# A change to a kernel

A Trainium2 kernel in raw Bass. Each change is traced through the code before it is run; then its result is given, and at the end why.

## The inputs

The reference program's inputs, by name, type and shape:

~~~text
L0_attn_a_x: float32 [16, 256, 128]
L0_attn_a_Wq: float32 [128, 128]
L0_attn_a_bq: float32 [128]
L0_attn_a_Wk: float32 [128, 128]
L0_attn_a_bk: float32 [128]
L0_attn_a_Wv: float32 [128, 128]
L0_attn_a_bv: float32 [128]
L0_attn_a_Wo: float32 [128, 128]
L0_attn_a_bo: float32 [128]
L0_attn_a_rw: float32 [16, 8, 64]
L0_attn_b_Wq: float32 [128, 128]
L0_attn_b_bq: float32 [128]
L0_attn_b_Wk: float32 [128, 128]
L0_attn_b_bk: float32 [128]
L0_attn_b_Wv: float32 [128, 128]
L0_attn_b_bv: float32 [128]
L0_attn_b_Wo: float32 [128, 128]
L0_attn_b_bo: float32 [128]
L0_ffn_wqkv: float32 [2, 128, 1536]
L0_ffn_q_scale: float32 [2, 64]
L0_ffn_k_scale: float32 [2, 64]
L0_ffn_wo: float32 [2, 512, 128]
L0_ffn_ln_g: float32 [2, 128]
L0_ffn_ln_b: float32 [2, 128]
L0_ffn_w1: float32 [2, 128, 682]
L0_ffn_b1: float32 [2, 682]
L0_ffn_w2: float32 [2, 341, 128]
L0_ffn_b2: float32 [2, 128]
~~~

## The kernel

This version passes the check below. Parts that the changes do not touch are left out, as marked.

~~~python
from contextlib import ExitStack, contextmanager
import numpy as np
import concourse.bass as bass
from concourse import mybir
F32 = mybir.dt.float32
F32R = mybir.dt.float32r
BF16 = mybir.dt.bfloat16
ACT = mybir.ActivationFunctionType
ALU = mybir.AluOpType
AX = mybir.AxisListType
P = 128
SEQS, SEQ, DIM = 16, 256, 128
TOK = SEQS * SEQ
PAIR = 2 * SEQ
PAIRS = TOK // PAIR
DEPTH = 2
HEADS, DH, WINDOW = 8, 64, 64
INNER = HEADS * DH
# ... lines 19 to 26 left out
def rotary_tables():
# ... lines 28 to 32 left out
    scale = base[None] ** ((t - SEQ // 2) / (WINDOW // 2))[:, None]
    two = lambda a: np.concatenate([a, a], 1)
    cos, sin, scale = two(np.cos(ang)), two(np.sin(ang)), two(scale)
    sign = np.where(np.arange(DH) < DH // 2, -1.0, 1.0)[None]
    qk_scale = 8.0
    tabs = np.stack([cos * scale * qk_scale, sign * sin * scale * qk_scale, cos / scale, sign * sin / scale], 1)
# ... lines 39 to 56 left out
def load_block(nc, K):
    with nc.Block() as block:
        @block.sync
        def _(sp):
            sp.dma_start(K.ident[:], K.d["c_ident"]).then_inc(K.s.const_in, 16)
            sp.dma_start(K.tok[:], K.d["L0_attn_a_x"].rearrange("b (u p) c -> p (b u) c", p=P)).then_inc(K.s.x_in, 16)
            sp.dma_start(K.rsum[:, 0, 0, 0:2 * P], K.d["c_mask"]).then_inc(K.s.const_in, 16)
            sp.dma_start(K.mean_w[:], K.d["c_mean"]).then_inc(K.s.const_in, 16)
            sp.dma_start(K.cent_w[:], K.d["c_cent"]).then_inc(K.s.const_in, 16)
            sp.wait_ge(K.s.const_in, 16 * 4)
        @block.gpsimd
        def _(pool):
            pool.memset(K.eps[:], EPS_LN)
            pool.memset(K.ssb[:], SS_BIAS)
            pool.memset(K.mhalf[:], -0.5)
            pool.memset(K.rsb[:], float(20.0 * np.log(2.0)))
        @block.tensor
        def _(pe):
            pe.wait_ge(K.s.const_in, 16 * 4)
            pe.wait_ge(K.s.x_in, 16)
            for j in range(PAIRS):
                if j >= 2:
                    pe.wait_ge(K.s.xt_out, j - 1)
                for q in range(4):
                    mm = pe.transpose(K.proj[j % 2][:, q * P:(q + 1) * P], K.tok[:, 4 * j + q, :], K.ident[:])
                mm.then_inc(K.s.xt_done, 1)
        @block.vector
        def _(dve):
            dve.wait_ge(K.s.const_in, 16 * 4)
            dve.tensor_copy(K.mask[:], K.rsum[:, 0, 0, 0:2 * P])
            dve.tensor_copy(K.identb[:], K.ident[:])
            for j in range(PAIRS):
                dve.wait_ge(K.s.xt_done, j + 1)
                dve.tensor_copy(K.X[:, j * PAIR:(j + 1) * PAIR], K.proj[j % 2][:]).then_inc(K.s.xt_out, 1)
def store_block(nc, K):
    with nc.Block() as block:
        @block.vector
        def _(dve):
            for j in range(PAIRS):
                sl = slice(j * PAIR, (j + 1) * PAIR)
                dve.tensor_tensor(K.X[:, sl], K.X[:, sl], K.Y[:, sl], ALU.add).then_inc(K.s.fin_sum, 1)
            for j in range(PAIRS):
                dve.wait_ge(K.s.fin_t, j + 1)
                dve.tensor_copy(K.tok[:, 4 * j:4 * j + 4, :], K.proj[j % 2][:].rearrange("p (q c) -> p q c", c=P)).then_inc(K.s.fin_out, 1)
        @block.tensor
        def _(pe):
            for j in range(PAIRS):
                pe.wait_ge(K.s.fin_sum, j + 1)
                if j >= 2:
                    pe.wait_ge(K.s.fin_out, j - 1)
                for q in range(4):
                    t0 = j * PAIR + q * P
                    mm = pe.transpose(K.proj[j % 2][:, q * P:(q + 1) * P], K.X[:, t0:t0 + P], K.ident[:])
                mm.then_inc(K.s.fin_t, 1)
        @block.sync
        def _(sp):
            out = K.out.rearrange("b (u p) c -> p (b u) c", p=P)
            for j in range(PAIRS):
# ... lines 115 to 138 stand in the diff
                if add_y:
                    pe.wait_ge(S.ln_add, p + 1)
                if p >= 4:
                    pe.wait_ge(S.ln_nrm, PAIRS * n + p - 3)
                pe.matmul(cent[p % 4][:], K.cent_w[:], K.X[:, pair(p)], start=True, stop=True).then_inc(S.ln_cent, 1)
            def variance(p):
                pe.wait_ge(S.ln_sq, PAIRS * n + p + 1)
                if p >= 2:
                    pe.wait_ge(S.ln_log, PAIRS * n + p - 1)
                pe.matmul(var[p % 2][:], K.mean_w[:], K.lnq[:, p % 2], start=True, stop=True).then_inc(S.ln_var, 1)
            centre(0)
            centre(1)
            for p in range(PAIRS):
                if p + 2 < PAIRS:
                    centre(p + 2)
                variance(p)
        @block.scalar
        def _(act):
            act.preload_act_table_set("natural_log_exp_and_others")
            def square(p):
                act.wait_ge(S.ln_cent, PAIRS * n + p + 1)
                if p >= 2:
                    act.wait_ge(S.ln_var, PAIRS * n + p - 1)
                act.activation(K.lnq[:, p % 2], cent[p % 4][:], ACT.Square).then_inc(S.ln_sq, 1)
            def inverse_root(p):
                act.wait_ge(S.ln_var, PAIRS * n + p + 1)
                act.activation(K.lnl[:, p % 2], var[p % 2][:], ACT.Ln, bias=K.eps[:]).then_inc(S.ln_log, 1)
                act.wait_ge(S.ln_log, PAIRS * n + p + 1)
                if p >= 2:
                    act.wait_ge(S.ln_nrm, PAIRS * n + p - 1)
                act.activation(K.lnr[:, p % 2], K.lnl[:, p % 2], ACT.Exp, scale=-0.5).then_inc(S.ln_rstd, 1)
            square(0)
            for p in range(PAIRS):
                if p + 1 < PAIRS:
                    square(p + 1)
                inverse_root(p)
        @block.vector
        def _(dve):
            for p in range(PAIRS):
                m = K.split_n * PAIRS + p
                dve.wait_ge(S.ln_rstd, PAIRS * n + p + 1)
                if split and p >= 2:
                    dve.wait_ge(S.ln_lo, m - 1)
                out = K.lnf[:, p % 2] if split else K.Y[:, pair(p)]
                dve.tensor_tensor(out, cent[p % 4][:], K.lnr[:, p % 2], ALU.mult).then_inc(S.ln_nrm, 1)
                if split:
                    dve.wait_ge(S.ln_nrm, PAIRS * n + p + 1)
# ... lines 186 to 213 stand in the diff
    sp.dma_start(K.stage1[:], d["L0_ffn_w1"][l]).then_inc(S.wm_in, 16)
    sp.dma_start(K.w2[:, 0:2, :], d["L0_ffn_w2"][l, 0:2 * P].rearrange("(c p) n -> p c n", p=P)).then_inc(S.wm_in, 16)
    sp.dma_start(K.w2[0:HID - 2 * P, 2, :], d["L0_ffn_w2"][l, 2 * P:HID]).then_inc(S.wm_in, 16)
# ... lines 217 to 222 left out
def split_mlp_weights(pool, K, n):
    S = K.s
# ... lines 225 to 227 left out
    pool.tensor_tensor(K.w1_lo, K.stage1[:], K.w1_hi.bitcast(F32), ALU.subtract)
TILES = 4 * PAIRS
LEAD = 5
FIRST, LAST = -LEAD - 1, TILES + 2
tokens = lambda t: slice(t * P, (t + 1) * P)
# ... lines 233 to 237 left out
def load_shifted(sp, K, n, q):
    S, b = K.s, q % 2
    src = K.Y[:, q * PAIR:(q + 1) * PAIR]
    if q >= 2:
        sp.wait_ge(S.f_lo, PAIRS * n + q - 1)
    sp.dma_start(K.hs[0:64, b], src[0:64]).then_inc((S.f_h0, S.f_h1)[b], 16)
    sp.dma_start(K.hs[64:128, b].rearrange("p (s t) -> p s t", s=2)[:, :, 1:SEQ],
                 src[64:128].rearrange("p (s t) -> p s t", s=2)[:, :, 0:SEQ - 1]).then_inc((S.f_h0, S.f_h1)[b], 16)
def split_product(pe, K, bank, q, t, w):
    b = q % 2
    pe.matmul(bank, K.hhi[:, b, tokens(t)], K.wqkv_hi[:, w], start=True, stop=False)
    pe.matmul(bank, K.hhi[:, b, tokens(t)], K.wqkv_lo[:, w], start=False, stop=False)
    return pe.matmul(bank, K.hlo[:, b, tokens(t)], K.wqkv_hi[:, w], start=False, stop=True)
def query_key(pe, K, n, j, banks):
    S = K.s
# ... lines 253 to 260 left out
    S = K.s
# ... lines 262 to 265 left out
def times_cos(dve, K, n, j, w, banks):
    S, t, r = K.s, j % 4, j % 2
# ... lines 268 to 270 left out
    return dve.tensor_tensor(heads(K.m1[:, r, w]), heads(banks[w][:]),
                             K.tab[:, t % 2, 2 * w].unsqueeze(1).broadcast_to([P, HEADS, DH]), ALU.mult)
def times_sin(dve, K, n, j, w, banks):
    S, t, r = K.s, j % 4, j % 2
# ... lines 275 to 277 left out
    return dve.tensor_tensor(halves(K.m2[:, r, w]), halves(banks[w][:])[:, :, ::-1],
                             K.tab[:, t % 2, 2 * w + 1].rearrange("p (a d) -> p a d", a=2).unsqueeze(1).broadcast_to(
                                 [P, HEADS, 2, DH // 2]), ALU.mult)
def norms(dve, K, n, j):
    S = K.s
    dve.wait_ge(S.f_sq, 2 * TILES * n + 2 * j + 2)
    dve.tensor_reduce(K.ss16[:], K.sq.rearrange("p w (h d) -> p (w h) d", d=DH), AX.X, ALU.add).then_inc(S.f_ss, 1)
# ... lines 285 to 289 left out
    S = K.s
# ... lines 291 to 295 left out
def high_parts(dve, K, n, q):
    S = K.s
    dve.wait_ge((S.f_h0, S.f_h1)[q % 2], 16 * PAIRS * n + 32 * (q // 2 + 1))
    if q >= 2:
        dve.wait_ge(S.f_v, TILES * n + 4 * (q - 1))
    dve.tensor_copy(K.hhi[:, q % 2], K.hs[:, q % 2]).then_inc(S.f_hi, 1)
def squares(act, K, n, j, banks):
    S = K.s
    for w in range(2):
# ... lines 305 to 307 left out
        act.activation(K.sq[:, w], banks[w][:], ACT.Square).then_inc(S.f_sq, 1)
def keep_values(act, K, n, m, bank):
    S = K.s
# ... lines 311 to 316 left out
    S = K.s
# ... lines 318 to 323 left out
    S, r = K.s, j % 2
# ... lines 325 to 329 left out
def scale(pool, K, n, j):
    S, r = K.s, j % 2
    for w in (1, 0):
        pool.wait_ge(S.f_sum, 2 * TILES * n + 2 * j + w + 1)
        pool.wait_ge(S.f_rn, TILES * n + j + 1)
        pool.tensor_tensor(heads(K.sm[:, r, w]), heads(K.sm[:, r, w]),
                           K.rnt[:, r, w * HEADS:(w + 1) * HEADS].unsqueeze(2).broadcast_to([P, HEADS, DH]),
                           ALU.mult).then_inc(S.f_scl, 1)
def low_parts(pool, K, n, q):
    S = K.s
    pool.wait_ge(S.f_hi, PAIRS * n + q + 1)
    pool.tensor_tensor(K.hlo[:, q % 2], K.hs[:, q % 2], K.hhi[:, q % 2].bitcast(F32), ALU.subtract).then_inc(S.f_lo, 1)
def attention_block(nc, K, n):
# ... lines 343 to 348 stand in the diff
            def middle_values(q):
                b = q % 2
                for s in range(2):
                    sp.wait_ge(S.f_ve, TILES * n + 4 * q + 2 * s + 2)
# ... lines 353 to 360 stand in the diff
                    load_shifted(sp, K, n, q + 2)
# ... lines 362 to 368 stand in the diff
                    pe.wait_ge(S.f_ve, TILES * n + m)
                split_product(pe, K, K.ob[:], m // 4, m % 4, 2).then_inc(S.f_v, 1)
# ... lines 371 to 376 stand in the diff
                for e in range(2):
                    if i >= 1:
                        pe.wait_ge(S.f_ex, 2 * TILES * n + 2 * (i - 1) + e + 1)
                    pe.matmul(K.sc[e][:].rearrange("p (s k) -> p s k", s=2), K.identb[:],
                              K.mask[:].unsqueeze(1).broadcast_to([P, 2, 2 * P]), start=True, stop=False)
                for s in range(2):
                    for w in (1, 0, 3, 2):
                        first = s * SEQ + max(0, w - 1) * WINDOW
                        keys = slice(first, s * SEQ + (w + 1) * WINDOW)
                        rows = slice(s * SEQ + w * WINDOW, s * SEQ + (w + 1) * WINDOW)
                        at = s * SEQ + w // 2 * P
                        for e in range(2):
                            r = slice(e * DH, (e + 1) * DH)
                            mm = pe.matmul(K.sc[e][w % 2 * 64:w % 2 * 64 + 64, at:at + keys.stop - keys.start],
# ... lines 391 to 400 left out
            def attend(i):
# ... lines 402 to 410 left out
                for s in range(2):
                    for k, (q0, q1) in enumerate(((0, P), (P, P + 64), (P + 64, SEQ))):
                        for e in range(2):
                            hc = slice((2 * c + e) * DH, (2 * c + e + 1) * DH)
                            blk = 2 * s + min(k, 1)
                            q = slice(0, P) if k == 0 else slice((k - 1) * 64, k * 64)
                            mm = pe.matmul(K.ob[e * DH:(e + 1) * DH, s * SEQ + q0:s * SEQ + q1],
                                           K.v[:, b, 3 * s + k, hc], K.ptb[:, r, e, blk, q], start=True, stop=True)
# ... lines 419 to 425 left out
            def project(i):
                p, c = divmod(i, 4)
                pe.wait_ge(S.f_ot, TILES * n + i + 1)
# ... lines 429 to 434 stand in the diff
                if 0 <= i < TILES:
                    scores(i)
                if 0 <= i + 3 < TILES:
# ... lines 438 to 442 left out
                if 0 <= i + LEAD - 1 < TILES:
                    turn_tile(i, i + LEAD - 1, 1)
                if 1 <= i <= TILES:
# ... lines 446 to 451 stand in the diff
                for e in range(2):
                    dve.wait_ge(S.f_sc, 2 * TILES * n + 2 * i + e + 1)
                    dve.tensor_reduce(K.nmax[:, e], blocks(K.sc[e][:]), AX.X, ALU.max, negate=True).then_inc(S.f_mx, 1)
            def keep_probabilities(i):
                dve.wait_ge(S.f_pt, 2 * TILES * n + 2 * i + 1)
                if i >= 2:
                    dve.wait_ge(S.f_pv, TILES * n + i - 1)
                dve.tensor_copy(K.ptb[:, i % 2, 0], blocks(pt[0][:])).then_inc(S.f_p0, 1)
# ... lines 460 to 469 stand in the diff
                    times_sin(dve, K, n, j, 0, K.proj)
                if 0 <= i < TILES:
# ... lines 472 to 480 left out
                    inverses(i)
                if 0 <= j - 1 < TILES:
# ... lines 483 to 490 stand in the diff
        def _(act):
            act.preload_act_table_set("natural_log_exp_and_others")
            def exponentials(i):
                r = i % 2
                for e in range(2):
# ... lines 496 to 498 left out
                    for k in range(4):
                        ins = act.activation(K.prob[:, r, e, k], K.sc[e][:, tokens(k)], ACT.Exp,
                                             bias=K.nmax[:, e, k:k + 1], accum_out=K.den[:, r, e, k:k + 1])
                    ins.then_inc(S.f_ex, 1)
            def keep_probabilities(i):
# ... lines 504 to 506 left out
                act.copy(K.ptb[:, i % 2, 1], blocks(pt[1][:])).then_inc(S.f_p1, 1)
            def keep_output(i):
# ... lines 509 to 511 left out
                act.copy(K.ot[:, i % 4], K.ob[:]).then_inc(S.f_ot, 1)
            def inverse_norms(j):
                act.wait_ge(S.f_cl, TILES * n + j + 1)
                act.activation(K.lss[:], K.ssc[:], ACT.Ln, scale=SS_SCALE, bias=K.ssb[:]).then_inc(S.f_ln, 1)
                act.wait_ge(S.f_ln, logarithms(n, j))
# ... lines 517 to 526 stand in the diff
                    keep_probabilities(i - 1)
                if 0 <= i < TILES:
                    exponentials(i)
# ... lines 530 to 536 left out
        def _(pool):
            def normalise(i):
                r = i % 2
                for e in range(2):
# ... lines 541 to 546 stand in the diff
                    normalise(i - 1)
                if 0 <= j - 1 < TILES:
                    scale(pool, K, n, j - 1)
                if i % 4 == 1 and 1 <= i and i // 4 + 2 < PAIRS:
# ... lines 551 to 558 stand in the diff
def mlp_block(nc, K, n):
    S = K.s
    NM = len(HID_CHUNKS)
    UPS = NM * PAIRS
    cent = (K.pt[0], K.pt[1], K.sc[0], K.sc[1])
    var = (K.ss, K.ob)
    pair = lambda p: slice(p * PAIR, (p + 1) * PAIR)
    with nc.Block() as block:
        @block.sync
        def _(sp):
            for k, (p0, p1) in enumerate(SHIFTS):
                c0, c1 = p0 * PAIR, p1 * PAIR
                sp.dma_start(K.shifted[0:64, c0:c1], K.Y[0:64, c0:c1]).then_inc(S.g_h[k], 16)
                sp.dma_start(K.shifted[64:128, c0:c1].rearrange("p (s t) -> p s t", t=SEQ)[:, :, 1:SEQ],
                             K.Y[64:128, c0:c1].rearrange("p (s t) -> p s t", t=SEQ)[:, :, 0:SEQ - 1]).then_inc(S.g_h[k], 16)
            if (n + 1) % DEPTH:
                load_attention_weights(sp, K, n + 1)
                for q in range(2):
                    sp.wait_ge(S.ff_y, PAIRS * n + q + 1)
                    load_shifted(sp, K, n + 1, q)
        @block.gpsimd
        def _(pool):
# ... lines 581 to 588 stand in the diff
                    sums(pool, K, n + 1, j)
                    pool.wait_ge(S.f_cl, TILES * (n + 1) + j + 1)
                    pool.tensor_tensor(K.rnt[:, j % 2], K.ssc[:], K.mhalf[:].broadcast_to([P, 2 * HEADS]), ALU.pow).then_inc(S.f_rn, 1)
                    if j < LEAD - 1:
                        scale(pool, K, n + 1, j)
        @block.tensor
        def _(pe):
            def centre(p):
                for k, (p0, p1) in enumerate(SHIFTS):
                    if p == p0:
                        pe.wait_ge(S.g_h[k], 32 * n + 32)
                if p == 0:
                    pe.wait_ge(S.g_z, n + 1)
                if p >= 4:
                    pe.wait_ge(S.g_t, PAIRS * n + p - 3)
                pe.matmul(cent[p % 4][:], K.cent_w[:], K.shifted[:, pair(p)], start=True, stop=True).then_inc(S.g_ct, 1)
            def variance(p):
                pe.wait_ge(S.g_sq, PAIRS * n + p + 1)
                if p >= 2:
                    pe.wait_ge(S.g_ln, PAIRS * n + p - 1)
                pe.matmul(var[p % 2][:], K.mean_w[:], K.lnq[:, p % 2], start=True, stop=True).then_inc(S.g_var, 1)
            def up(x):
# ... lines 611 to 615 left out
                for side in (1, 0):
                    bank = (K.proj if side else K.sc)[x % 2]
# ... lines 618 to 635 left out
            centre(0)
            centre(1)
            for p in range(PAIRS):
                if p + 2 < PAIRS:
                    centre(p + 2)
                variance(p)
            def early(x):
# ... lines 643 to 652 stand in the diff
                    if s == 2:
                        pe.wait_ge(S.f_ve, TILES * (n + 1) + 3)
                    else:
                        pe.wait_ge(S.f_tq, TILES * (n + 1) + s - 2)
                    transposes(pe, K, n + 1, s - 2, 1, K.ss)
                if 2 <= s < LEAD + 1 and r == 2:
                    pe.wait_ge(S.f_tk, TILES * (n + 1) + s - 1)
                    transposes(pe, K, n + 1, s - 2, 0, K.ss)
            for x in range(UPS):
# ... lines 662 to 664 left out
                if (n + 1) % DEPTH:
                    early(x)
            down(UPS - 1)
            if (n + 1) % DEPTH:
                early(UPS)
        @block.scalar
        def _(act):
            act.preload_act_table_set("natural_log_exp_and_others")
            def square(p):
                act.wait_ge(S.g_ct, PAIRS * n + p + 1)
                if p >= 2:
                    act.wait_ge(S.g_var, PAIRS * n + p - 1)
                act.activation(K.lnq[:, p % 2], cent[p % 4][:], ACT.Square).then_inc(S.g_sq, 1)
            def inverse_root(p):
                act.wait_ge(S.g_var, PAIRS * n + p + 1)
                act.activation(K.lnl[:, p % 2], var[p % 2][:], ACT.Ln, bias=K.eps[:]).then_inc(S.g_ln, 1)
                act.wait_ge(S.g_ln, PAIRS * n + p + 1)
                if p >= 2:
                    act.wait_ge(S.g_t, PAIRS * n + p - 1)
                act.activation(K.lnr[:, p % 2], K.lnl[:, p % 2], ACT.Exp, scale=-0.5).then_inc(S.g_rs, 1)
            def gelu(x):
# ... lines 686 to 690 left out
                act.activation(K.gl[0:hn, x % 2], K.proj[x % 2][0:hn, :], ACT.Gelu,
                               bias=K.colb[0:hn, 2 * m + 1:2 * m + 2]).then_inc(S.gl, 1)
            square(0)
            for p in range(PAIRS):
                if p + 1 < PAIRS:
                    square(p + 1)
                inverse_root(p)
            act.preload_act_table_set("gelu_and_others")
            for x in range(UPS + 1):
                if x < UPS:
                    gelu(x)
                if (n + 1) % DEPTH:
# ... lines 703 to 705 left out
                    if x in (11, 12, 13):
                        keep_values(act, K, n + 1, x - 11, K.ss)
                    if r == 2 and 2 <= s < LEAD + 1:
                        keep_queries(act, K, n + 1, s - 2, K.ss)
        @block.vector
        def _(dve):
            def normal(p):
                dve.wait_ge(S.g_rs, PAIRS * n + p + 1)
                dve.scalar_tensor_tensor(K.normed[:, pair(p)], cent[p % 4][:], K.colp[:, 0:1], K.lnr[:, p % 2],
                                         ALU.mult, ALU.mult).then_inc(S.g_t, 1)
            def split(p):
# ... lines 717 to 720 left out
                dve.tensor_scalar(K.ghi[:, b], K.normed[:, pair(p)], K.colp[:, 1:2], None, ALU.add).then_inc(S.g_hi, 1)
                dve.wait_ge(S.g_hi, PAIRS * n + p + 1)
                dve.scalar_tensor_tensor(K.glo[:, b], K.normed[:, pair(p)], K.colp[:, 1:2], K.ghi[:, b].bitcast(F32),
                                         ALU.add, ALU.subtract).then_inc(S.g_lo, 1)
            def gate(x):
# ... lines 726 to 731 left out
                dve.scalar_tensor_tensor(K.u[0:hn, x % 2], K.sc[x % 2][0:hn, :], K.colb[0:hn, 2 * m:2 * m + 1],
                                         K.gl[0:hn, x % 2], ALU.add, ALU.mult).then_inc(S.u, 1)
            def residual(p):
                dve.wait_ge(S.dn, UPS * n + NM * (p + 1))
                dve.scalar_tensor_tensor(K.Y[:, pair(p)], K.ob[:], K.colp[:, 2:3], K.Y[:, pair(p)], ALU.add, ALU.add).then_inc(S.ff_y, 1)
# ... lines 737 to 770 left out
def linear_attention_block(nc, K, A):
    S = K.s
# ... lines 773 to 775 left out
    with nc.Block() as block:
        @block.gpsimd
        def _(pool):
            pool.memset(A.bd[:], 0.0).then_inc(S.a_zero, 1)
            pool.memset(A.k2[:], 0.0)
            pool.memset(A.v[:], 1.0)
            pool.memset(A.eps[:], A_EPS)
        @block.sync
        def _(sp):
            for k, name in enumerate(("Wq", "Wk", "Wv", "Wo")):
                sp.dma_start(A.w[:, k], d["L0_attn_a_" + name]).then_inc(S.a_in, 16)
            for k, name in enumerate(("bq", "bk", "bo")):
                sp.dma_start(A.b[:, k:k + 1], d["L0_attn_a_" + name].rearrange("(p o) -> p o", o=1)).then_inc(S.a_in, 16)
            sp.dma_start(A.bv[:], d["L0_attn_a_bv"].partition_broadcast(P)).then_inc(S.a_in, 16)
            sp.dma_start(A.hm[:], d["c_hm"]).then_inc(S.a_in, 16)
            sp.wait_ge(S.a_zero, 1)
            for h in range(A_HEADS):
                sp.dma_start(A.bd[h * A_DK:(h + 1) * A_DK, h % 4 * A_F:(h % 4 + 1) * A_F], d["L0_attn_a_rw"][h]).then_inc(S.a_in, 16)
        @block.vector
        def _(dve):
            dve.wait_ge(S.a_in, 16 * (9 + A_HEADS))
            dve.tensor_copy(A.w_hi[:], A.w[:, 0:3]).then_inc(S.a_whi, 1)
            dve.wait_ge(S.a_whi, 1)
            dve.tensor_tensor(A.w_lo[:], A.w[:, 0:3], A.w_hi[:].bitcast(F32), ALU.subtract)
    with nc.Block() as block:
        @block.tensor
        def _(pe):
# ... lines 803 to 907 left out
        def _(act):
            act.preload_act_table_set("natural_log_exp_and_others")
            def keep(g, w):
# ... lines 911 to 913 left out
                act.activation((A.q, A.k)[w][:, g % 2], proj[:], ACT.Identity, bias=A.b[:, w:w + 1]).then_inc(S.a_qk, 1)
# ... lines 915 to 923 left out
            def inverse(g):
                act.wait_ge(S.a_o, 2 * g + 2)
                act.activation(A.lnd[:], den[:], ACT.Ln, bias=A.eps[:]).then_inc(S.a_ln, 1)
# ... lines 927 to 929 left out
                act.activation(A.rd[:], A.lnd[:], ACT.Exp, scale=-1.0).then_inc(S.a_rd, 1)
# ... lines 931 to 948 left out
        def _(pool):
            for g in range(PAIRS):
                for x in range(4):
                    a, jp = divmod(x, 2)
                    for kk in range(2):
                        j = 2 * jp + kk
                        part = A.kp[:, 2 * a:2 * a + 2, j * 256:(j + 1) * 256]
                        pool.wait_ge(S.a_kr, 8 * g + 2 * x + kk + 1)
                        pool.tensor_tensor(part, part, A.eps[:].unsqueeze(2).broadcast_to([P, 2, 256]), ALU.add).then_inc(S.a_ke, 1)
        @block.vector
        def _(dve):
# ... lines 960 to 986 left out
            def divide(g):
# ... lines 988 to 990 left out
                dve.tensor_tensor(A.on[:], num[:], A.rd[:], ALU.mult).then_inc(S.a_on, 1)
            def residual(g):
                sl = slice(g * PAIR, (g + 1) * PAIR)
                dve.wait_ge(S.a_w, g + 1)
                dve.scalar_tensor_tensor(K.X[:, sl], num[:], A.b[:, 2:3], K.X[:, sl], ALU.add, ALU.add).then_inc(S.a_x, 1)
# ... lines 996 to 1027 left out
def column_attention_block(nc, K, B):
    S = K.s
# ... lines 1030 to 1033 left out
    with nc.Block() as block:
        @block.gpsimd
        def _(pool):
            pool.memset(B.rd[:], 0.0)
            pool.memset(B.ks[:].bitcast(F32), 0.0)
        @block.sync
        def _(sp):
            for k, name in enumerate(("Wq", "Wk", "Wv", "Wo")):
                sp.dma_start(B.w[:, k], d["L0_attn_b_" + name]).then_inc(S.b_in, 16)
            for k, name in enumerate(("bq", "bk")):
                for x in range(B_DH):
                    sp.dma_start(B.b[x * B_G:(x + 1) * B_G, k:k + 1],
                                 d["L0_attn_b_" + name].rearrange("(g x o) -> x g o", x=B_DH, o=1)[x], allow_slow_non_contiguous=True).then_inc(S.b_in, 16)
            for k, name in enumerate(("bv", "bo")):
                sp.dma_start(B.b[:, 2 + k:3 + k], d["L0_attn_b_" + name].rearrange("(p o) -> p o", o=1)).then_inc(S.b_in, 16)
            sp.dma_start(B.sel[:], d["c_sel"]).then_inc(S.b_in, 16)
            sp.dma_start(B.dm[:], d["c_dm"]).then_inc(S.b_in, 16)
        @block.vector
        def _(dve):
            dve.wait_ge(S.b_in, 16 * 24)
            by_x = lambda w: w.rearrange("p j (x g) -> p j x g", g=B_G)
            by_g = lambda w: w.rearrange("p j (g x) -> p j x g", x=B_DH)
            dve.tensor_copy(by_x(B.w_hi[:, 0:2]), by_g(B.w[:, 0:2])).then_inc(S.b_whi, 1)
            dve.tensor_copy(B.w_hi[:, 2], B.w[:, 2]).then_inc(S.b_whi, 1)
            dve.tensor_scalar(B.bs[:], B.b[:, 0:2], B_SCALE, None, ALU.mult)
            dve.wait_ge(S.b_whi, 2)
            dve.tensor_tensor(by_x(B.w_lo[:, 0:2]), by_g(B.w[:, 0:2]), by_x(B.w_hi[:, 0:2].bitcast(F32)), ALU.subtract)
            dve.tensor_tensor(B.w_lo[:, 2], B.w[:, 2], B.w_hi[:, 2].bitcast(F32), ALU.subtract)
    bank = lambda g, j: score_banks[j] if g == 0 else K.ob
    with nc.Block() as block:
        @block.sync
        def _(sp):
# ... lines 1066 to 1093 left out
        def _(pool):
            def parts(g):
                for j in range(2):
# ... lines 1097 to 1101 left out
                    pool.tensor_tensor(B.lo[:, j], B.full[:, j], B.hi[:, j].bitcast(F32), ALU.subtract).then_inc(S.b_lo, 1)
# ... lines 1103 to 1119 left out
        def _(pe):
# ... lines 1121 to 1193 left out
        def _(dve):
            def keep(g, j):
                dve.wait_ge(S.b_proj, 3 * g + j + 1)
                if j == 2:
                    dve.tensor_scalar(K.Y[:, g * PAIR:(g + 1) * PAIR], bank(g, j)[:], B.b[:, 2:3], None, ALU.add).then_inc(S.b_full, 1)
# ... lines 1199 to 1201 left out
                dve.tensor_scalar(B.full[:, j], bank(g, j)[:], B_SCALE, B.bs[:, j:j + 1], ALU.mult, ALU.add).then_inc(S.b_full, 1)
            def maxima(q, G, h):
                for n, c in enumerate(B_HALVES[h]):
                    dve.wait_ge(S.b_sc, 16 * q + 4 * G + 2 * h + n + 1)
                    dve.tensor_reduce(B.nm[:, 4 * (G % 2) + c], score_banks[c][:].rearrange("p (b a) -> p b a", b=2),
                                      AX.X, ALU.max, negate=True).then_inc(S.b_mx, 1)
# ... lines 1208 to 1218 left out
            def widen(q):
# ... lines 1220 to 1222 left out
                for ah in range(2):
                    src = K.pt[0][:, ah * P:(ah + 1) * P].rearrange("p (c k) -> p c k", k=32)[:, :, 0:4]
                    ins = dve.tensor_tensor(B.z[:, ah].rearrange("p (c k t) -> p c k t", c=4, k=4),
                                            src.unsqueeze(3).broadcast_to([P, 4, 4, B_T]),
                                            B.dm[:].unsqueeze(1).unsqueeze(1).broadcast_to([P, 4, 4, B_T]), ALU.mult)
                ins.then_inc(S.b_z, 1)
            def weigh(q):
# ... lines 1230 to 1233 left out
                dve.tensor_tensor(B.o[:], K.pt[0][:, SEQ:2 * SEQ], K.Y[:, q * SEQ:(q + 1) * SEQ], ALU.mult).then_inc(S.b_o, 1)
            def residual(q):
                sl = slice(q * SEQ, (q + 1) * SEQ)
                dve.wait_ge(S.b_wo, q + 1)
                dve.scalar_tensor_tensor(K.X[:, sl], K.pt[0][:, 0:SEQ], B.b[:, 3:4], K.X[:, sl], ALU.add, ALU.add).then_inc(S.b_x, 1)
# ... lines 1239 to 1263 left out
        def _(act):
            act.preload_act_table_set("exp_and_others")
            for q in range(SEQS):
                for G in range(4):
                    for h in range(2):
                        for n, c in enumerate(B_HALVES[h]):
# ... lines 1270 to 1273 left out
                            for bt in range(2):
                                act.activation(B.E[:, slot, bt], score_banks[c][:, bt * SEQ:(bt + 1) * SEQ], ACT.Exp,
                                               bias=B.nm[:, slot, bt:bt + 1], accum_out=B.dn[:, slot, bt:bt + 1]).then_inc(S.b_ex, 1)
class Semaphores:
    def __init__(self, new):
# ... lines 1279 to 1286 left out
        self.ln_cent = new("ln_cent")
        self.ln_sq = new("ln_sq")
        self.ln_var = new("ln_var")
        self.ln_log = new("ln_log")
        self.ln_rstd = new("ln_rstd")
        self.ln_nrm = new("ln_nrm")
        self.ln_hi = new("ln_hi")
# ... lines 1294 to 1303 stand in the diff
        self.f_lo = new("f_lo")
        self.f_q = new("f_q")
        self.f_sq = new("f_sq")
# ... lines 1307 to 1394 left out
def ffn(nc, K, rep):
    with ExitStack() as ctx:
        def sb(name, shape, dt=F32):
            return ctx.enter_context(nc.sbuf_tensor(f"ffn{rep}_" + name, shape, dt))
        K.wqkv_hi = sb("wqkv_hi", [P, 3, INNER], F32R)
        K.wqkv_lo = sb("wqkv_lo", [P, 3, INNER], F32R)
        K.w1_hi = sb("w1_hi", [P, 6 * P], F32R)[:, 0:2 * HID]
        K.w1_lo = sb("w1_lo", [P, 6 * P], F32R)[:, 0:2 * HID]
        K.wo = sb("wo", [P, CHUNKS, P])
        K.w2 = sb("w2", [P, 3, P])
        K.colb = sb("colb", [P, 6])
        K.cols = sb("cols", [P, 4, DH])
        K.tab = sb("tab", [P, 2, 4, DH])
        K.hhi = sb("hhi", [P, 2, PAIR], F32R)
        K.hlo = sb("hlo", [P, 2, PAIR], F32R)
        K.v = sb("v", [P, 2, 6, INNER])
        K.ss16 = sb("ss16", [P, 2 * HEADS])
        K.ssc = sb("ssc", [P, 2 * HEADS])
        K.lss = sb("lss", [P, 2 * HEADS])
        K.rnt = sb("rnt", [P, 2, 2 * HEADS])
        K.nmax = sb("nmax", [P, 2, 4])
        K.den = sb("den", [P, 2, 2, 4])
        K.rden = sb("rden", [P, 2, 2, 4])
        K.prob = sb("prob", [P, 2, 2, 4, P])
        K.ptb = sb("ptb", [P, 2, 2, 4, P])
        K.ot = sb("ot", [P, CHUNKS, PAIR])
        K.m1, K.m2, K.sm = K.pa, K.pb, K.rsum
        K.sq, K.hs = K.rn[:, 0], K.rn[:, 1]
        K.qT = sb("qT", [P, 2, CHUNKS, PAIR])
        K.kT = sb("kT", [P, 2, CHUNKS, PAIR])
        K.normed, K.shifted = (x[:].rearrange("p b c t -> p (b c t)") for x in (K.qT, K.kT))
        K.stage = K.v[:].rearrange("p a b c -> p (a b c)")
        K.rot = K.stage[:, 3 * INNER:4 * INNER].rearrange("p (a b d) -> p a b d", a=2, b=4)
# ... lines 1428 to 1436 stand in the diff
def linear_attention(nc, K):
    with ExitStack() as ctx:
        def sb(name, shape, dt=F32):
            return ctx.enter_context(nc.sbuf_tensor("linear_" + name, shape, dt))
        A = Bag()
        A.w = sb("w", [P, 4, P])
        A.b = sb("b", [P, 3])
        A.eps = sb("eps", [P, 1])
# ... lines 1445 to 1449 left out
        A.q = sb("q", [P, 2, PAIR])
        A.k = sb("k", [P, 2, PAIR])
        A.v = sb("v", [P, 2, 4, A_M, 32])
        A.kp = sb("kp", [P, 4, A_HEADS * A_F])
        A.qp = sb("qp", [P, 2, A_M, PAIR])
        A.kvs = sb("kvs", [P, PAIR])
        A.k2 = sb("k2", [P, 2, 2, A_M, 32])
        A.lnd = sb("lnd", [P, PAIR])
        A.rd = sb("rd", [P, PAIR])
        A.on = sb("on", [P, PAIR])
        linear_attention_block(nc, K, A)
def column_attention(nc, K):
    with ExitStack() as ctx:
# ... lines 1463 to 1470 left out
        B.full = sb("full", [P, 2, PAIR])
        B.hi = sb("hi", [P, 2, PAIR], F32R)
        B.lo = sb("lo", [P, 2, PAIR], F32R)
# ... lines 1474 to 1488 left out
def split_parts(nc, K, stage):
    with nc.sbuf_tensor(stage + "_HI", [P, TOK], F32R) as K.HI, nc.sbuf_tensor(stage + "_LO", [P, TOK], F32R) as K.LO:
        yield
def build(nc, d, out):
    with ExitStack() as ctx:
        K = Bag()
        K.d, K.out = d, out
        K.s = Semaphores(lambda name: ctx.enter_context(nc.semaphore(name)))
# ... lines 1497 to 1500 left out
        K.X = sb("X", [P, TOK])
        K.Y = sb("Y", [P, TOK])
        K.tok = K.Y[:].rearrange("p (j c) -> p j c", c=P)
        K.ident = sb("ident", [P, P])
        K.identb = sb("identb", [P, P], BF16)
        K.mask = sb("mask", [P, 2 * P], BF16)
        K.mean_w = sb("mean_w", [P, P])
        K.cent_w = sb("cent_w", [P, P])
        K.eps = sb("eps", [P, 1])
        K.ssb = sb("ssb", [P, 1])
        K.mhalf = sb("mhalf", [P, 1])
        K.rsb = sb("rsb", [P, 1])
        K.colp = sb("colp", [P, 3])
        K.rn = sb("rn", [P, 2, 2, PAIR])
        K.pa = sb("pa", [P, 2, 2, PAIR])
        K.pb = sb("pb", [P, 2, 2, PAIR])
        K.rsum = sb("rsum", [P, 2, 2, PAIR])
        K.lnq, K.lnl, K.lnr, K.lnf = K.pb[:, 0], K.pb[:, 1], K.rsum[:, 0], K.rsum[:, 1]
        K.proj = [ps("proj0"), ps("proj1")]
        K.sc = [ps("sc0"), ps("sc1")]
        K.pt = [ps("pt0"), ps("pt1")]
        K.ss, K.ob = ps("ss"), ps("ob")
# ... lines 1523 to 1545 left out
~~~

## The check

Each version is built for the chip and then run in the instruction-level simulator with its race detector on. The run must end, and the outputs must be finite and agree with the reference within bounds. A version can fail by a data race, a semaphore race, a deadlock, NaN or inf, wrong values, a read of memory that it has not written, or a refusal by the build. The simulator fills memory that was never written with NaN and refuses most reads of bytes that still belong to an earlier tile. The race detector takes semaphore waits and drains, with what follows from them, as order. Queue order serves between TensorE's matmuls and transposes, except in the row-tile case below; on another engine it does not order a compute instruction's write after an earlier compute instruction's read, whatever the distance. It also counts as data races, when nothing orders them, two engines on one PSUM bank and 32-partition quadrant, reads included; two matmuls from different row tiles of one tiling mode into one bank and quadrant; and two Pool instructions in which different Q7 cores both read or both write the same 16 partitions, the cores being counted from each operand's start partition. A wait on an engine's compute instruction covers its earlier compute instructions. Most reads of SBUF or PSUM bytes last written under another tensor's name are refused, padding included.

## Change 1, to the kernel above

~~~diff
--- before.py
+++ after.py
@@ -115,24 +115,17 @@
                 sp.wait_ge(K.s.fin_out, j + 1)
                 sp.dma_start(out[:, 4 * j:4 * j + 4, :], K.tok[:, 4 * j:4 * j + 4, :]).then_inc(K.s.stored, 16)
             sp.wait_ge(K.s.stored, 16 * PAIRS)
-def norm_block(nc, K, n, add_y=False, split=False, layer=None):
+def norm_block(nc, K, n, add_y=False, split=False):
     S = K.s
     cent = (K.pt[0], K.pt[1], K.sc[0], K.sc[1])
     var = (K.ss, K.ob)
     pair = lambda p: slice(p * PAIR, (p + 1) * PAIR)
     with nc.Block() as block:
-        if layer is not None:
-            @block.sync
-            def _(sp):
-                load_attention_weights(sp, K, layer)
         @block.gpsimd
         def _(pool):
             if add_y:
                 for p in range(PAIRS):
                     pool.tensor_tensor(K.X[:, pair(p)], K.X[:, pair(p)], K.Y[:, pair(p)], ALU.add).then_inc(S.ln_add, 1)
-            if layer is not None:
-                pool.memset(K.hs, 0.0)
-                split_attention_weights(pool, K, layer)
         @block.tensor
         def _(pe):
             def centre(p):
@@ -186,28 +179,39 @@
                     dve.tensor_copy(K.HI[:, pair(p)], out).then_inc(S.ln_hi, 1)
                     dve.wait_ge(S.ln_hi, m + 1)
                     dve.tensor_tensor(K.LO[:, pair(p)], out, K.HI[:, pair(p)].bitcast(F32), ALU.subtract).then_inc(S.ln_lo, 1)
-ATT_LOADS = 16 * 9
+ATT_LOADS = 16 * 8
 MLP_LOADS = 16 * 12
 def load_attention_weights(sp, K, n):
     S, d, l = K.s, K.d, n % DEPTH
-    sp.dma_start(K.stage[:, 0:3 * INNER], d["L0_ffn_wqkv"][l]).then_inc(S.wa_in, 16)
+    part = lambda k: slice(k * INNER, (k + 1) * INNER)
+    for k in range(2):
+        sp.dma_start(K.stage[:, part(k)], d["L0_ffn_wqkv"][l, :, part(k)]).then_inc(S.wa_w[k], 16)
     sp.dma_start(K.rot, d["c_rot"]).then_inc(S.wa_in, 16)
-    sp.dma_start(K.wo[:], d["L0_ffn_wo"][l].rearrange("(c p) n -> p c n", p=P)).then_inc(S.wa_in, 16)
     for k, name in enumerate(("L0_ffn_q_scale", "L0_ffn_k_scale")):
         sp.dma_start(K.cols[:, 2 * k], d[name][l].partition_broadcast(P)).then_inc(S.wa_in, 16)
         for h in range(2):
             sp.dma_start(K.cols[:, 2 * k + 1, h * 32:(h + 1) * 32],
                          d[name][l, (1 - h) * 32:(2 - h) * 32].partition_broadcast(P)).then_inc(S.wa_in, 16)
-def split_attention_weights(pool, K, n):
+    sp.dma_start(K.stage[:, part(2)], d["L0_ffn_wqkv"][l, :, part(2)]).then_inc(S.wa_w[2], 16)
+    sp.dma_start(K.wo[:], d["L0_ffn_wo"][l].rearrange("(c p) n -> p c n", p=P)).then_inc(S.wa_in, 16)
+def split_query_key_weights(pool, K, n):
     S = K.s
     part = lambda k: K.stage[:, k * INNER:(k + 1) * INNER]
+    for k in range(2):
+        pool.wait_ge(S.wa_w[k], 16 * (n + 1))
+        pool.tensor_copy(K.wqkv_hi[:, k], part(k)).then_inc(S.wa_hi, 1)
     pool.wait_ge(S.wa_in, ATT_LOADS * (n + 1))
-    for k in range(3):
-        pool.tensor_copy(K.wqkv_hi[:, k], part(k)).then_inc(S.wa_hi, 1)
     pool.tensor_tensor(K.tab[:], K.rot, K.cols[:].unsqueeze(1).broadcast_to([P, 2, 4, DH]), ALU.mult)
-    for k in range(3):
+    for k in range(2):
         pool.wait_ge(S.wa_hi, 3 * n + k + 1)
         pool.tensor_tensor(K.wqkv_lo[:, k], part(k), K.wqkv_hi[:, k].bitcast(F32), ALU.subtract).then_inc(S.wa_lo, 1)
+def split_value_weights(pool, K, n):
+    S = K.s
+    part = K.stage[:, 2 * INNER:3 * INNER]
+    pool.wait_ge(S.wa_w[2], 16 * (n + 1))
+    pool.tensor_copy(K.wqkv_hi[:, 2], part).then_inc(S.wa_hi, 1)
+    pool.wait_ge(S.wa_hi, 3 * n + 3)
+    pool.tensor_tensor(K.wqkv_lo[:, 2], part, K.wqkv_hi[:, 2].bitcast(F32), ALU.subtract).then_inc(S.wa_lo, 1)
 def load_mlp_weights(sp, K, n):
     S, d, l = K.s, K.d, n % DEPTH
     column = lambda x: x.rearrange("(p o) -> p o", o=1)
@@ -343,6 +347,10 @@
     S = K.s
     pt = K.pt
     begin = 0 if n % DEPTH else FIRST
+    entry = PAIRS * (n + 1)
+    pair = lambda p: slice(p * PAIR, (p + 1) * PAIR)
+    ahead = 5
+    due = lambda i, k: ahead + i - FIRST - 1 - k if 0 < i - FIRST - k <= PAIRS - ahead else None
     with nc.Block() as block:
         @block.sync
         def _(sp):
@@ -353,8 +361,11 @@
                     sp.dma_start(K.v[0:64, b, 3 * s + 1], K.v[64:128, b, 3 * s]).then_inc((S.f_vm0, S.f_vm1)[b], 16)
                     sp.dma_start(K.v[64:128, b, 3 * s + 1], K.v[0:64, b, 3 * s + 2]).then_inc((S.f_vm0, S.f_vm1)[b], 16)
             if begin < 0:
-                load_shifted(sp, K, n, 0)
-                load_shifted(sp, K, n, 1)
+                load_attention_weights(sp, K, n)
+                sp.wait_ge(S.f_z, n // DEPTH + 1)
+                for q in range(2):
+                    sp.wait_ge(S.ln_nrm, entry + q + 1)
+                    load_shifted(sp, K, n, q)
             load_mlp_weights(sp, K, n)
             for q in range(PAIRS):
                 if q + 2 < PAIRS:
@@ -362,7 +373,18 @@
                 middle_values(q)
         @block.tensor
         def _(pe):
+            def centre(p):
+                if p >= 2:
+                    pe.wait_ge(S.ln_nrm, entry + p - 1)
+                pe.matmul(K.sc[p % 2][:], K.cent_w[:], K.X[:, pair(p)], start=True, stop=True).then_inc(S.ln_cent, 1)
+            def variance(p):
+                pe.wait_ge(S.ln_sq, entry + p + 1)
+                if p >= 1:
+                    pe.wait_ge(S.ln_log, entry + p)
+                pe.matmul(K.ss[:], K.mean_w[:], K.nq[:, p % 2], start=True, stop=True).then_inc(S.ln_var, 1)
             def values(m, i):
+                if m == 0 and begin < 0:
+                    pe.wait_ge(S.wa_lo, 3 * (n + 1))
                 if i >= 2:
                     pe.wait_ge(S.f_ot, TILES * n + i - 1)
                 elif m >= 1:
@@ -371,6 +393,8 @@
             def scores(i):
                 p, c = divmod(i, 4)
                 b = p % 2
+                if i == 0 and begin < 0:
+                    pe.wait_ge(S.ln_nrm, entry + PAIRS)
                 if c == 0:
                     pe.wait_ge(S.f_tq, TILES * n + 4 * (p + 1))
                     pe.wait_ge(S.f_tk, TILES * n + 4 * (p + 1))
@@ -429,6 +453,14 @@
                 if c == 0 and p >= 1:
                     pe.wait_ge(S.f_y, PAIRS * n + p)
                 pe.matmul(K.ss[:], K.wo[:, c], K.ot[:, c], start=(c == 0), stop=(c == CHUNKS - 1)).then_inc(S.f_wo, 1)
+            if begin < 0:
+                centre(0)
+                centre(1)
+                for p in range(ahead):
+                    variance(p)
+                    if p + 2 < ahead:
+                        centre(p + 2)
+                pe.wait_ge(S.wa_lo, 3 * n + 2)
             for i in range(begin, LAST):
                 if 0 <= i + LEAD < TILES:
                     query_key(pe, K, n, i + LEAD, K.proj)
@@ -446,6 +478,10 @@
                     attend(i - 1)
                 if 0 <= i + LEAD - 1 < TILES:
                     turn_tile(i, i + LEAD - 1, 0)
+                if i < 0 and due(i, 1) is not None:
+                    variance(due(i, 1))
+                if i < 0 and due(i, 0) is not None:
+                    centre(due(i, 0))
         @block.vector
         def _(dve):
             def maxima(i):
@@ -460,10 +496,18 @@
             def inverses(i):
                 dve.wait_ge(S.f_ex, 2 * TILES * n + 2 * i + 2)
                 dve.reciprocal(K.rden[:, i % 2], K.den[:, i % 2]).then_inc(S.f_rd, 1)
+            def normal(p):
+                dve.wait_ge(S.ln_rstd, entry + p + 1)
+                dve.tensor_tensor(K.Y[:, pair(p)], K.sc[p % 2][:], K.nr[:, p % 2], ALU.mult).then_inc(S.ln_nrm, 1)
             def residual(p):
                 sl = slice(p * PAIR, (p + 1) * PAIR)
                 dve.wait_ge(S.f_wo, TILES * n + 4 * (p + 1))
                 dve.tensor_tensor(K.Y[:, sl], K.ss[:], K.Y[:, sl], ALU.add).then_inc(S.f_y, 1)
+            if begin < 0:
+                for p in range(ahead):
+                    normal(p)
+                    if p in (2, 4):
+                        high_parts(dve, K, n, p // 2 - 1)
             for i in range(begin, LAST):
                 j = i + LEAD
                 if 0 <= j < TILES:
@@ -483,8 +527,8 @@
                     keep_keys(dve, K, n, j - 1, pt[1])
                 if i % 4 == 1 and i >= 5:
                     residual((i - 5) // 4)
-                if i in (FIRST, FIRST + 2):
-                    high_parts(dve, K, n, (i - FIRST) // 2)
+                if i < 0 and due(i, 2) is not None:
+                    normal(due(i, 2))
                 if i % 4 == 0 and 0 <= i and i // 4 + 2 < PAIRS:
                     high_parts(dve, K, n, i // 4 + 2)
         @block.scalar
@@ -517,10 +561,32 @@
                 if j >= 2:
                     act.wait_ge(S.f_scl, 2 * TILES * n + 2 * (j - 1))
                 act.activation(K.rnt[:, j % 2], K.lss[:], ACT.Exp, scale=-0.5, bias=K.rsb[:]).then_inc(S.f_rn, 1)
+            def square(p):
+                act.wait_ge(S.ln_cent, entry + p + 1)
+                if p >= 2:
+                    act.wait_ge(S.ln_var, entry + p - 1)
+                act.activation(K.nq[:, p % 2], K.sc[p % 2][:], ACT.Square).then_inc(S.ln_sq, 1)
+            def inverse_root(p):
+                act.wait_ge(S.ln_var, entry + p + 1)
+                act.activation(K.nl[:, p % 2], K.ss[:], ACT.Ln, bias=K.eps[:]).then_inc(S.ln_log, 1)
+                act.wait_ge(S.ln_log, entry + p + 1)
+                if p >= 2:
+                    act.wait_ge(S.ln_nrm, entry + p - 1)
+                act.activation(K.nr[:, p % 2], K.nl[:, p % 2], ACT.Exp, scale=-0.5).then_inc(S.ln_rstd, 1)
+            if begin < 0:
+                square(0)
+                for p in range(ahead):
+                    if p + 1 < ahead:
+                        square(p + 1)
+                    inverse_root(p)
             for i in range(begin, LAST):
                 j = i + LEAD
                 if 0 <= j < TILES:
                     squares(act, K, n, j, K.proj)
+                if i < 0 and due(i, 2) is not None:
+                    inverse_root(due(i, 2))
+                if i < 0 and due(i, 1) is not None:
+                    square(due(i, 1))
                 if 0 <= i + 3 < TILES:
                     keep_values(act, K, n, i + 3, K.ob)
                 if 1 <= i <= TILES:
@@ -541,6 +607,13 @@
                     pool.wait_ge(S.f_rd, TILES * n + i + 1)
                     pool.tensor_tensor(K.prob[:, r, e], K.prob[:, r, e], K.rden[:, r, e].unsqueeze(2).broadcast_to([P, 4, P]),
                                        ALU.mult).then_inc(S.f_pn, 1)
+            if begin < 0:
+                pool.memset(K.hs, 0.0).then_inc(S.f_z, 1)
+                pool.wait_ge(S.f_z, n // DEPTH + 1)
+                split_query_key_weights(pool, K, n)
+                low_parts(pool, K, n, 0)
+                split_value_weights(pool, K, n)
+                low_parts(pool, K, n, 1)
             for i in range(begin, LAST):
                 j = i + LEAD
                 if 1 <= i <= TILES:
@@ -551,8 +624,6 @@
                     low_parts(pool, K, n, i // 4 + 2)
                 if 0 <= j < TILES:
                     sums(pool, K, n, j)
-                if i in (FIRST, FIRST + 2):
-                    low_parts(pool, K, n, (i - FIRST) // 2)
                 if i == TILES - LEAD:
                     split_mlp_weights(pool, K, n)
 SHIFTS = ((0, 1), (1, 2), (2, 4), (4, 6), (6, 8))
@@ -581,8 +652,9 @@
             pool.memset(K.shifted[64:128].rearrange("p (s t) -> p s t", t=SEQ)[:, :, 0:1], 0.0).then_inc(S.g_z, 1)
             if (n + 1) % DEPTH:
                 pool.wait_ge(S.g_z, n + 1)
-                split_attention_weights(pool, K, n + 1)
+                split_query_key_weights(pool, K, n + 1)
                 low_parts(pool, K, n + 1, 0)
+                split_value_weights(pool, K, n + 1)
                 for j in range(LEAD):
                     if j == 2:
                         low_parts(pool, K, n + 1, 1)
@@ -643,10 +715,12 @@
                 s, r = divmod(x - 7, 3)
                 if r == 0 and 0 <= s < LEAD:
                     if s == 0:
-                        pe.wait_ge(S.wa_lo, 3 * (n + 2))
+                        pe.wait_ge(S.wa_lo, 3 * (n + 1) + 2)
                     query_key(pe, K, n + 1, s, K.pt)
                 if x in (11, 12, 13):
-                    if x > 11:
+                    if x == 11:
+                        pe.wait_ge(S.wa_lo, 3 * (n + 2))
+                    else:
                         pe.wait_ge(S.f_ve, TILES * (n + 1) + x - 11)
                     split_product(pe, K, K.ss[:], 0, x - 11, 2).then_inc(S.f_v, 1)
                 if 2 <= s < LEAD + 1 and r == 1:
@@ -1294,10 +1368,12 @@
         self.ln_lo = new("ln_lo")
         self.ln_add = new("ln_add")
         self.wa_in = new("wa_in")
+        self.wa_w = [new(f"wa_w{k}") for k in range(3)]
         self.wa_hi = new("wa_hi")
         self.wa_lo = new("wa_lo")
         self.wm_in = new("wm_in")
         self.wm_hi = new("wm_hi")
+        self.f_z = new("f_z")
         self.f_h0 = new("f_h0")
         self.f_h1 = new("f_h1")
         self.f_hi = new("f_hi")
@@ -1428,9 +1504,10 @@
         K.stage1 = sb("stage1", [P, 2 * HID])
         K.ghi = sb("ghi", [P, 2, PAIR], F32R)
         K.glo = sb("glo", [P, 2, PAIR], F32R)
+        K.nq, K.nl = (K.ptb[:, r].rearrange("p e k j -> p e (k j)") for r in range(2))
+        K.nr = K.ot[:, 0:2]
         K.gl, K.u = (x[:, 0].rearrange("p e k j -> p e (k j)") for x in (K.prob, K.ptb))
         n = rep * DEPTH
-        norm_block(nc, K, 2 * rep + 1, layer=n)
         for l in range(DEPTH):
             attention_block(nc, K, n + l)
             mlp_block(nc, K, n + l)
~~~

### Trace

1. Hunks in order.
 - `norm_block` loses `layer`: its sync loads, `memset(K.hs)` and weight split.
 - Loads: `ATT_LOADS` 16*9 to 16*8, `wa_w[0..2]` added; the split becomes query/key and value halves.
 - `attention_block`: `entry`, `ahead`, `due`; SP loads weights, waits `f_z` and `ln_nrm`. PE gains `centre`/`variance` on `K.sc`, `K.ss` and waits in `values` and `scores`. DVE gains `normal` and moved `high_parts`; Act gains `square`/`inverse_root`; Pool gains a prologue.
 - `mlp_block`: value split after `low_parts(0)`; PE waits change to `3 * (n + 1) + 2` and, at x == 11, `3 * (n + 2)`.
 - Semaphores `wa_w`, `f_z`; `K.nq`, `K.nl` view `K.ptb`, `K.nr` views `K.ot`; the call to `norm_block` goes.

2. Counter bases. The removed call used index 2*rep+1, so its counts began at PAIRS*(2*rep+1). Now n = 2*rep and `entry = PAIRS * (n + 1)` is the same. PAIRS = 8, and entry code runs only with `begin < 0` (n even). `f_z` gets one increment per rep against `n // DEPTH + 1`: 1, 2. Consistent.

3. Load counts. `wa_in`: rot 1, scales 2*(1+2) = 6, wo 1, total 8, matching 16*8. Each `wa_w[k]` gets one DMA per n; the wait is 16*(n+1). `wa_hi` gives 2 then 1, with waits 3n+1, 3n+2, 3n+3. `wa_lo` likewise: 3n+2 after query/key, 3n+3 after value. No partial sum of a shared DMA semaphore is used.

4. `due` by hand, FIRST = -6. due(i,0): i=-5,-4,-3 give 5,6,7. due(i,1): i=-4,-3,-2 give 5,6,7. due(i,2): i=-3,-2,-1 give 5,6,7. With the prologue's 0..4, every pair is centred, squared, reduced and normalised once.

5. Prologue progress. PE: c0, c1, v0, c2, v1, c3, v2, c4, v3, v4. Act: s0, s1, r0, s2, r1, s3, r2, s4, r3, r4. c2 waits `ln_nrm` entry+1, from normal(0), from r0, from v0, which needs only s0. s2 needs c2, before v1. c4 waits entry+3, normal(2), which stands before `high_parts(0)` on DVE. `high_parts(0)` needs `f_h0` 32: SP needs `f_z` (Pool's first instruction) and entry+1. `high_parts(1)` needs entry+2. Pool then needs `wa_w`, `wa_in`, `f_hi`, all supplied without PE's loop. No cycle.

6. Does the interleaved part deadlock? PE at i=-5 ends with centre(5), waiting entry+4. At i=-4 it ends variance(5), centre(6). Act at i=-4 does `squares` of j=1, then square(5); centre(5) precedes that `query_key` on PE, so no later dependency arises. At i=-3 Act does squares(2), inverse_root(5), square(6); variance(5) is also before query_key(2). PE variance(6) at i=-3 waits `ln_sq` entry+7 and `ln_log` entry+6, both early in Act's i=-3. centre(7) waits entry+6, normal(5) at the end of DVE's i=-3; DVE before it needs `keep_keys(1)`, whose transposes PE issues before centre(7). Act i=-2 gives inverse_root(6), square(7); PE i=-2 gives variance(7); Act and DVE i=-1 finish pair 7. `scores(0)` at i=0 waits entry+8, already reachable. The interior of `turn_tile` is left out; the placement adds no wait on PE work later than those already needed.

7. PSUM. centre(p) overwrites `sc[p % 2]` after entry+p-1, normal(p-2), whose chain through rstd and variance covers Square(p-2). Normal(p) reads only after Square(p) finished, so Act and DVE are not on one bank at once. `K.ss`: variance(p) waits `ln_log` entry+p, i.e. Ln(p-1) done. `scores` and `project` come after entry+8, which implies Ln(7) and normal(7). `values` writes `K.ob`, which the entry code does not use. `keep_keys` names `pt[1]`; the query transposes' bank is unprinted.

8. Scratch reuse. `nq[p%2]`: Square waits `ln_var` entry+p-1, so variance(p-2) has read. `nr[p%2]`: Exp waits entry+p-1, so normal(p-2) has read. `nl[p%2]`: could Ln(p) overwrite what Exp(p-2) reads, Act's queue giving no order? inverse_root(p-1) waited `ln_log` entry+p, completion of Ln(p-1), which covers the earlier Exp(p-2). Closed by `act.wait_ge(S.ln_log, entry + p + 1)`.

9. Do `ptb` and `ot` get their proper data too soon? `keep_probabilities(0)` waits `f_pt`, issued by PE after `scores(0)`, which waited entry+8. Normal(7) followed Exp(7), variance(7) and all reads of `nq`, `nl`; DVE's completions up to normal(7) cover `nr`. `keep_output` writes `K.ot` later still. The shapes are [P,2,512] each, under their own tensor's name, written before read.

10. `K.Y` now appears inside the block: who orders the DMA reads? Pairs 0 and 1 wait explicitly. Pair 2: `load_shifted(2)` waits only `f_lo` 8n+1, from `low_parts(0)`, from `f_hi` 8n+1, from `high_parts(0)`, issued after normal(2). A completed engine instruction covers earlier ones, so Y pair 2 is ordered. Pair 3: `f_lo` 8n+2 goes back to `high_parts(1)`, after normal(4). Pair 4: `f_lo` 8n+3 goes to `high_parts(2)` at i=0, after normal(7). Pairs 5 to 7 follow. The choice `if p in (2, 4)` closes this exactly.

11. `K.hs`: the memset increments `f_z`, SP waits it before both loads, so the zero column at 64:128 survives and no write overlaps. The two DMAs per pair give 32 on `f_h0`/`f_h1`; the next on the same semaphore waits `f_lo`, after the earlier full count was consumed. The Pool operands there all start at partition 0.

12. `K.stage` overlies `K.v`. Rot sits in `v[:,0,3]`, value weights in `v[:,0,2]`. The first `keep_values` follows values(0), which waits `wa_lo` 3(n+1), covering every split read and the `K.tab` product. `query_key(0)` starts after 3n+2, which covers both query/key parts, and `K.tab`, written before the first `wa_lo`. `K.wo` is inside the full `wa_in` wait.

13. MLP side, next layer n+1. Query/key at x=7 waits 3(n+1)+2; value at x=11 waits 3(n+2). Pool's value split now stands behind `low_parts(0)`, needing `f_hi` of pair 0, which follows `ff_y` of pair 0; query_key at x=7 uses that same `hlo`. `keep_values` for x=11 follows PE's `f_v`. No stale weights and no cycle.

14. Legality. Act Square/Ln/Exp and the fp32 matmuls use [P,512] operands, one bank each. DVE `normal` takes one PSUM input. Pool touches SBUF only. No new tensor, four new semaphores.

15. Weighing. Riskiest access is the DMA read of `K.Y` pairs 2 and 3, closed by `high_parts` standing after normal(2) and normal(4). The second is reuse of `K.sc` and `K.ptb`, closed by `pe.wait_ge(S.ln_nrm, entry + PAIRS)`. No printed line leaves a fault; the remainder is in unprinted waits. A pass is forecast.

Verdict before the run: it passes the check (chance of passing: 86 in 100).

### Result

The version passed the check. It also gave the right result on a Trainium2 chip.

## Why change 1 passed

A near version failed with a data race:

~~~text
PsumBankConflict: PSUM bank conflict (core 0): PE WRITE(sc1) and the earlier DVE READ(sc1) both use PSUM bank 3, partitions 0-31, and nothing orders them: the earlier instruction is DVE instruction #192 and engine PE is only synchronized with DVE instructions through #191.
Prior Instruction I-4819 : DVE TensorTensor wait:S[ln_rstd]>=16 out=[dt.float32@Y_set+3584:[[4096, 128], [1, 512]]] in=[dt.float32@sc1_set:[[512, 128], [1, 512]], dt.float32@ffn0_ot_set+512:[[2048, 128], [1, 512]]] op=AluOpType.mult  update:S[ln_nrm]++1
[cut]
~~~

From that version to this one:

~~~diff
--- before.py
+++ after.py
@@ -394,4 +394,6 @@
                 p, c = divmod(i, 4)
                 b = p % 2
+                if i == 0 and begin < 0:
+                    pe.wait_ge(S.ln_nrm, entry + PAIRS)
                 if c == 0:
                     pe.wait_ge(S.f_tq, TILES * n + 4 * (p + 1))
~~~

The easiest place to break is the hand-over of `K.sc`. The last three pairs are normalised inside the tile loop: `due(-1, 2)` is 7, so `normal(7)` is the last of them on DVE, at i = -1 after `keep_keys(3)`. It reads `K.sc[1]`. At i = 0 `scores(0)` overwrites both `K.sc` banks; for i = 0 it has no `f_ex` wait, and otherwise waits only for `f_tq` and `f_tk`. `keep_keys(3)` stands before `normal(7)`, so such a wait can be met while `normal(7)` still reads.

`pe.wait_ge(S.ln_nrm, entry + PAIRS)` closes this. With n = 0 it asks for 16, reached only when `normal(7)` completes.

The near version lacks exactly those two added lines. Its message names the DVE multiply waiting `ln_rstd` >= 16, reading `sc1`, writing `Y` at +3584 = 7 * 512: that is `normal(7)`. PE was ordered through DVE #191 and the reader is #192; #191 is likely `keep_keys(3)`, which the message does not name. The PE write is likely the mask matmul of `scores(0)` with e = 1.

The deciding rule is the check's and the message's: two engines on one PSUM bank and quadrant need an order. The Trainium skill's PSUM page says the chip raises an error there instead of stalling. The near version on a chip: not run.

The trace in hindsight. The forecast was right. Step 7 decided it, with step 15 naming the line: "`scores` and `project` come after entry+8". Step 4 gives pair 7 at i = -1 and step 6 finds the wait reachable, so the guard costs no deadlock. Step 15 put the `K.Y` reads first and this reuse second; the near run shows the second one break.



Step 6 left the interior of `turn_tile` open, and step 7 the bank of the query transposes; the pass settles both for the simulator. Step 13's `f_v` wait before `keep_values`, and in step 9 the wait before `keep_output` and the increment of `f_pt`, rest on left-out lines. The chip gave the right result for this version.

To carry over. When a prologue's work is spread into a loop that reuses its PSUM banks, check that the first new writer is ordered after the last old reader itself. A wait on an instruction issued earlier on the reader's engine does not cover it.
